# A change to a kernel

A Trainium2 kernel in raw Bass. Each change is traced through the code before it is run; then its result is given, and at the end why.

## The inputs

From the reference program:

~~~python
kernel_name = 'mk_early_fusion_d1_tok_img512_r4_7e329e'
~~~

The reference program's inputs, by name, type and shape:

~~~text
x: float32 [8, 1, 128, 128]
txt: float32 [8, 128, 128]
L0_tok_W1_w: float32 [128, 256]
L0_tok_W1_b: float32 [128]
L0_tok_W1_sw: float32 [128, 256]
L0_tok_W1_sb: float32 [128]
L0_tok_W2_w: float32 [128, 256]
L0_tok_W2_b: float32 [128]
L0_tok_W2_sw: float32 [128, 256]
L0_tok_W2_sb: float32 [128]
L0_tok_W3_w: float32 [128, 128]
L0_tok_W3_b: float32 [128]
L0_tok_eps_in1: float32 [256]
L0_tok_eps_out1: float32 [128]
L0_tok_eps_in2: float32 [256]
L0_tok_eps_out2: float32 [128]
L0_attn_Wq: float32 [128, 256]
L0_attn_bq: float32 [256]
L0_attn_Wk: float32 [128, 256]
L0_attn_bk: float32 [256]
L0_attn_Wv: float32 [128, 128]
L0_attn_bv: float32 [128]
L0_ffn_gate_w: float32 [8, 128]
L0_ffn_w1: float32 [8, 512, 128]
L0_ffn_w2: float32 [8, 128, 512]
L0_ffn_w3: float32 [8, 512, 128]
L0_ffn_sw1: float32 [512, 128]
L0_ffn_sw2: float32 [128, 512]
~~~

## The kernel

This version passes the check below. Parts that the changes do not touch are left out, as marked.

~~~python
import math
import numpy as np
import concourse.bass as bass
from concourse import mybir
from contextlib import ExitStack
B, IMG_SIDE, PATCH = 8, 128, 16
SIDE = IMG_SIDE // PATCH
N_IMG, N_TXT = SIDE * SIDE, 128
SEQ = N_IMG + N_TXT
D = 128
T = B * SEQ // 128
PAIRS = B // 2
TJ = 3
PT = TJ * 128
HEADS, DH = 8, 16
HS = 2 * HEADS
HSC = 8
LAM = 0.5
KC = PATCH * PATCH // 128
E, I = 8, 512
IC = I // 128
SLOT_TILES = (B * SEQ + E * 127) // 128
EPS = 1e-5
NPART = 3
Q_PARTS = (0, 1, 2, 0, 1, 0)
K_PARTS = (2, 1, 0, 1, 0, 0)
# ... lines 27 to 30 left out
W_COLS = dict(wq=2 * D, wk=2 * D, wv=D, w3=D, sw1=I, sw2=IC * D, gate=E)
C_COLS = dict(ident=128, tri=128, ones=128, pe=128, tile_no=SLOT_TILES, prio=E, token=T)
# ... lines 33 to 40 stand in the diff
    for name, n in cols.items():
        out[name] = slice(at, at + n)
        at += n
    return out, at
def build_kernel(nc, xT, txt, wn, npack, rows, wpack, cpack, w13, w2, out):
    F32, BF16 = mybir.dt.float32, mybir.dt.bfloat16
    I32, U32 = mybir.dt.int32, mybir.dt.uint32
    ALU, ACT, AX = mybir.AluOpType, mybir.ActivationFunctionType, mybir.AxisListType
# ... lines 49 to 55 left out
    with ctx:
        def sb(name, shape, dt=F32):
            return ctx.enter_context(nc.sbuf_tensor(name, shape, dt))
        def sem(name):
            return ctx.enter_context(nc.semaphore(name))
        bank = [ctx.enter_context(nc.psum_tensor(f"bank{i}", [128, 512], F32)) for i in range(8)]
        NST = 3
        SF = HS * PT // 2
        stacks = sb("stacks", [128, 2 * NST * 2 * SF], BF16)
# ... lines 65 to 74 stand in the diff
        rows_sb = sb("rows_sb", [128, 2, 128])
        wp_sb = sb("wp_sb", [128, WN])
        c_sb = sb("c_sb", [128, CN])
        def W(name):
            return wp_sb[:, WC[name]]
        def C(name):
            return c_sb[:, CC[name]]
# ... lines 82 to 92 left out
        bn_ = sb("bn_", [128, 2])
        bq4 = sb("bq4", [128, 2])
        peb = sb("peb", [128, 128])
        g_sb = free_q[:, 0:512]
        inner = free_q[:, 512:1024]
        gm = free_q[:, 1024:1536]
        ex = free_q[:, 1536:2048]
# ... lines 100 to 102 left out
        hn = sb("hn", [128, T, XW])
        hnT = sb("hnT", [128, T * 128])
        stats = sb("stats", [128, T, 6])
        mv = sb("mv", [128, T, 2])
# ... lines 107 to 116 stand in the diff
        mx_r = sb("mx_r", [128, TJ, HSC])
        mx_s = sb("mx_s", [128, 2, TJ, NPART, HSC], BF16)
        mx_p = sb("mx_p", [NPART * HSC, 2, PT], BF16)
        GH = TJ * HEADS // 2
        p_ring = sb("p_ring", [128, 2, GH, 2, SEQ])
        oT = sb("oT", [128, 2, 2, PT])
        rs = sb("rs", [128, TJ, HS])
        o1 = sb("o1", [128, TJ, HS, DH])
        o2 = sb("o2", [128, TJ * D])
        lg = sb("lg", [128, T, E])
        mxl = sb("mxl", [128, T])
        oh = sb("oh", [128, T, E])
        oh_b = sb("oh_b", [128, T, E], BF16)
        tri_b = sb("tri_b", [128, 128], BF16)
        ones_b = sb("ones_b", [128, 128], BF16)
# ... lines 132 to 138 left out
        rk = sb("rk", [128, T])
        rk_i = sb("rk_i", [128, T], I32)
        hi_f, lane_f, tile_f = [sb(n, [128, T]) for n in ("hi_f", "lane_f", "tile_f")]
        lane_no = sb("lane_no", [128, 128])
        lanes = sb("lanes", [128, T, 128], BF16)
# ... lines 144 to 151 left out
        et_i = sb("et_i", [128, SLOT_TILES], I32)
        empty = sb("empty", [128, HB])
        spaces = {"stack": [words, 0], "exp": [p_ring[:, :, :, :, :].rearrange("p a g s q -> p (a g s q)"), 0]}
        def carve(where, *shape):
            space, at = spaces[where]
            n = math.prod(shape)
            spaces[where][1] += n
            v = space[:, at:at + n]
# ... lines 160 to 166 stand in the diff
        gT = carve("exp", 2, I)
# ... lines 168 to 180 stand in the diff
        tok_mm = sem("tok_mm")
        gm_done = sem("gm_done")
# ... lines 183 to 189 stand in the diff
        misc_ready, misc0_ready = sem("misc_ready"), sem("misc0_ready")
# ... lines 191 to 193 left out
        split_done = [sem(f"split_done{i}") for i in range(NF)]
        part_ld = [[sem(f"part_ld{i}{c}") for c in range(2)] for i in range(NST)]
# ... lines 196 to 201 left out
        mx_evac, mx_split = sem("mx_evac"), sem("mx_split")
# ... lines 203 to 210 stand in the diff
        x_tr, x_cp, up_a, up_b, silu_done, gated, y_mm, y_cp = [sem(n) for n in (
            "x_tr", "x_cp", "up_a", "up_b", "silu_done", "gated", "y_mm", "y_cp")]
# ... lines 213 to 233 left out
        UP_BANKS, XT_BANK, Y_BANKS, RANK_BANK = ((2, 3), (4, 5)), 1, (6, 7), 1
# ... lines 235 to 250 left out
        def _(sp):
# ... lines 252 to 256 left out
            for j in range(2):
                sp.dma_start(h[:, 2 * j, :], txt[j, :, :]).then_inc(ld_txt[0], 16)
            sp.dma_start(rows_sb[:, :, :], rows.to_broadcast([128, 2, 128])).then_inc(ld_rows, 16)
            for j in range(2):
                sp.dma_start(h_txt[:, 1:PAIRS, 2 * j, :], txt_v[:, 1:PAIRS, j, :]).then_inc(ld_txt[1], 16)
            def ones_rows(b):
# ... lines 263 to 279 stand in the diff
                    sp.wait_ge(st_ready, TJ * HEADS * (p - NST + 1))
                for m, st, order in ((0, q_st[b], Q_PARTS), (1, k_st[b], K_PARTS)):
                    r = 4 * p + 2 * ch + m
                    sp.wait_ge(split_done[r % NF], r // NF + 1)
                    for j, part in enumerate(order[0:NPART]):
                        sp.dma_start(st[16 * j:16 * (j + 1), HSC * ch:HSC * (ch + 1), :].rearrange("p g t -> p (g t)"),
                                     parts[:, r % NF, part, :]).then_inc(part_ld[b][ch], 16)
            def copy_blocks(p, ch):
                b = p % NST
                sp.wait_ge(part_ld[b][ch], 16 * 2 * NPART * (p // NST + 1))
                for st, copies in ((q_st[b], Q_COPIES), (k_st[b], K_COPIES)):
                    for to, at, n in copies:
                        sp.dma_start(st[to:to + n, HSC * ch:HSC * (ch + 1), :], st[at:at + n, HSC * ch:HSC * (ch + 1), :]).then_inc(stack_ld[b][ch], 16)
# ... lines 293 to 309 stand in the diff
                if p == 2:
                    sp.wait_ge(zero_done, 1)
# ... lines 312 to 340 stand in the diff
            def link(ins):
                steps[0] += 1
                ins.then_inc(pool_step, 1)
                pool.wait_ge(pool_step, steps[0])
# ... lines 345 to 363 left out
            for r in (2, 3):
                f, pr = f_ring[:, r, :], parts[:, r, :, :]
                pool.wait_ge(r1_done, r + 1)
                pool.tensor_scalar(pr[:, 1, :], f, 1.0, 0.0, ALU.mult, ALU.add).then_inc(mid1_done, 1)
                pool.wait_ge(mid1_done, r - 1)
                pool.tensor_tensor(pr[:, 2, :], f, pr[:, 1, :], ALU.subtract).then_inc(split_done[r], 1)
                pool.wait_ge(split_done[r], 1)
# ... lines 371 to 379 stand in the diff
            def gather_rows(t):
                gather(xs[:, t, :], hb_dram, t, x_ld[t])
# ... lines 382 to 396 left out
            for i in range(NY):
                pool.wait_ge(stored[i], 16 * len(range(i, SLOT_TILES, NY)))
        @block.scalar
        def _(act):
# ... lines 401 to 408 stand in the diff
                else:
                    act.wait_ge(tr_done, copies(n))
                c = PT * (n % PAIRS)
                src = mbank(("hnT", 0, n - PAIRS)) if n >= PAIRS else bank[(5, 4)[n % 2]]
                act.activation(hnT[:, c:c + PT], src[:, 0:PT], ACT.Copy).then_inc(hnT_done, 1)
# ... lines 414 to 446 left out
            def exp(p, hd, i):
# ... lines 448 to 462 left out
            act.activation(wq_s[:, :], W("wq"), ACT.Copy, scale=DH ** -0.5).then_inc(wq_done, 1)
# ... lines 464 to 466 left out
            hi0(0)
# ... lines 468 to 481 stand in the diff
                    exp(p, hd, 0)
# ... lines 483 to 510 left out
            def silu(t):
                act.wait_ge(up_a, t + 1)
# ... lines 513 to 520 stand in the diff
            def link(ins):
                steps[0] += 1
                ins.then_inc(dve_step, 1)
                dve.wait_ge(dve_step, steps[0])
            def rsqrt_steps(y, v, u):
                yield dve.tensor_scalar(y.bitcast(I32), v.bitcast(I32), -0.5, float(0x5F3759DF), ALU.mult, ALU.add)
                for _ in range(3):
                    yield dve.tensor_tensor(u, v, y, ALU.mult)
                    yield dve.scalar_tensor_tensor(u, u, -0.5, y, ALU.mult, ALU.mult)
                    yield dve.scalar_tensor_tensor(y, u, 1.5, y, ALU.add, ALU.mult)
# ... lines 531 to 536 stand in the diff
            rsqrt(nz_y[:, :], nz_abs[:, :], nz_u[:, :])
            link(dve.tensor_tensor(noise[:, :], eps, nz_y[:, :], ALU.mult))
            dve.wait_ge(ld_c, 16)
            for m in range(2):
                dve.tensor_scalar(diag[:, m, :], ident, noise[:, 4 + m:5 + m], None, ALU.mult).then_inc(diag_done, 1)
            hj = h[:, :, :].rearrange("p (a j) d -> p a j d", j=TJ)
            def ln_stats(ts):
                for t in ts:
                    ins = dve.bn_stats(stats[:, t, :], h[:, t, :])
                link(ins)
                for t in ts:
                    ins = dve.bn_aggr(mv[:, t, :], stats[:, t, :])
                link(ins)
# ... lines 550 to 555 stand in the diff
                        .then_inc(hn_ready, 1)
            dve.wait_ge(ld_wn, 16)
            dve.wait_ge(eo_mm, 1)
            for m, wdst in enumerate((w1n, w2n)):
# ... lines 560 to 563 left out
                dve.tensor_tensor(wdst[:, :, :], wt[:, :, :], wn_sb[:, 2 * m, :, :], ALU.add).then_inc(noisy, 1)
                dve.wait_ge(noisy, m + 1)
            for m, (bb, ss) in enumerate((("b1", "sb1"), ("b2", "sb2"))):
                ins = dve.scalar_tensor_tensor(bn_[:, m:m + 1], N(ss), noise[:, 4 + m:5 + m], N(bb), ALU.mult, ALU.add)
            ins.then_inc(noisy, 1)
# ... lines 569 to 597 stand in the diff
                dve.wait_ge(hi0_done, n + 1)
                dve.scalar_tensor_tensor(f_ring[:, n, :], bank[PROJ0_BANKS[n]][:, 0:PT], bias_of(n), parts[:, n, 0, :], ALU.add, ALU.subtract)\
                    .then_inc(r1_done, 1)
            def low0(n):
                dve.wait_ge(mid0_done, n + 1)
# ... lines 603 to 618 left out
            def split_max(p, ch):
# ... lines 620 to 624 left out
                src = smax[:, p % 2, :, HSC * ch:HSC * (ch + 1)]
# ... lines 626 to 628 left out
                dve.tensor_tensor(mx_s[:, ch, :, 2, :], mx_r[:, :, :], mx_s[:, ch, :, 1, :], ALU.subtract).then_inc(mx_split, 1)
            def out_tile(p, n):
                item = ("out", p, n)
                j = LAST_OUT[n] if p == PAIRS - 1 else n
# ... lines 633 to 640 stand in the diff
                dve.wait_ge(out_read, TJ * (p + 1))
# ... lines 642 to 648 stand in the diff
                hnj = hn[:, :, :].rearrange("p (a j) x -> p a j x", j=TJ)
                link(dve.tensor_copy(hn[:, :, D], C("token")))
                dve.tensor_scalar(hnj[:, :, 0, D], hnj[:, :, 0, D], float(N_IMG), None, ALU.add)
# ... lines 652 to 654 left out
                dve.wait_ge(lane_mm, 1)
                dve.tensor_copy(lane_no[:, :], bank[RANK_BANK][:, 384:512]).then_inc(lane_no_done, 1)
# ... lines 657 to 679 left out
            rest0(0)
# ... lines 681 to 698 stand in the diff
                if (a + 1) % GH == 0:
                    split_max(0, a // GH)
            for p in range(PAIRS):
                for hd in range(HEADS):
# ... lines 703 to 709 left out
                    if hd == 0 and p == PAIRS - 1:
                        token_ids()
                        ln_scale(0, 6)
                    if hd >= 5 and p >= 1:
                        out_tile(p - 1, hd - 5)
# ... lines 715 to 743 stand in the diff
            link(dve.tensor_copy(tiles_e[:, :], cnt_i[:, :]))
# ... lines 745 to 749 left out
            link(dve.tensor_tensor(tile_oh[:, :, :], C("tile_no").rearrange("p (a n) -> p a n", a=1).to_broadcast([128, T, SLOT_TILES]),
# ... lines 751 to 756 stand in the diff
            link(dve.tensor_scalar(et_f[:, :], et_f[:, :], E - 1.0, None, ALU.min))
            dve.tensor_copy(et_i[:, :], et_f[:, :]).then_inc(et_done, 1)
# ... lines 759 to 798 left out
        def _(pe):
            pe.wait_ge(ld_c, 16)
            pe.wait_ge(diag_done, 2)
            for m in range(2):
# ... lines 803 to 809 stand in the diff
                    ins = pe.matmul(bank[2 * i + m][:, 0:n], (w1n, w2n)[m][:, kc, :], x_sb[:, kc, c], start=(kc == 0), stop=(kc == KC - 1))
                ins.then_inc(tok_mm, 1)
# ... lines 812 to 825 stand in the diff
                    wait_bank(("hnT", 0, n - PAIRS))
                dst = mbank(("hnT", 0, n - PAIRS)) if n >= PAIRS else bank[(5, 4)[n % 2]]
                for i in range(TJ):
                    ins = pe.transpose(dst[:, 128 * i:128 * (i + 1)], hn[:, TJ * (n % PAIRS) + i, 0:D], ident)
                ins.then_inc(misc_ready if n >= PAIRS else tr_done, 1)
# ... lines 831 to 840 left out
            def proj0(n, img):
# ... lines 842 to 846 left out
                dst, src = [v[:, 1, :] if img else v[:, 0:TJ:2, :] for v in tok]
# ... lines 848 to 856 left out
            def proj(p, n):
                tok = slice(PT * p, PT * (p + 1))
                pe.wait_ge(hnT_done, copies(p))
                item = ("proj", p, n)
                wait_bank(item)
                if n < 4:
                    pe.matmul(mbank(item)[:, 0:PT], weight_of(n), hnT[:, tok], start=True, stop=True).then_inc(misc_ready, 1)
                    return
                for j in range(TJ):
                    ins = pe.matmul(mbank(item)[:, 128 * j:128 * (j + 1)], hnT[:, PT * p + 128 * j:PT * p + 128 * (j + 1)], W("wv"), start=True, stop=True)
                ins.then_inc(misc_ready, 1)
# ... lines 868 to 892 left out
            def score_t(p, hd, i):
                g = TJ * (HEADS * p + hd) + i
                j = ORDER[i]
                if g % GH == 0:
# ... lines 897 to 903 stand in the diff
                    for r0, rn, bb in batches(j):
# ... lines 905 to 907 left out
                ins.then_inc(st_ready, 1)
# ... lines 909 to 934 left out
            def lane_numbers():
                pe.wait_ge(s_max, TJ * HEADS * PAIRS)
                pe.matmul(bank[RANK_BANK][:, 384:512], ones_b[:, :], tri_b[:, :], start=True, stop=True).then_inc(lane_mm, 1)
            def logits(t0, t1):
# ... lines 939 to 945 stand in the diff
                pe.wait_ge(hnT_done, copies(PAIRS + (4 * tc + 3) // TJ))
                if k == 0:
                    pe.wait_ge(s_max, TJ * HEADS * PAIRS)
                elif k < 3:
                    pe.wait_ge(exp_done, TJ * HEADS * PAIRS)
                elif k < 5:
                    pe.wait_ge(av_free[k - 3], 2 * PAIRS)
                else:
# ... lines 954 to 971 stand in the diff
            def sh_out(tc):
                pe.wait_ge(sh_act, IC * (tc + 1))
                if tc == 0:
                    pe.wait_ge(out_read, TJ * PAIRS)
                elif tc == 1:
                    pe.wait_ge(hnT_done, copies(PAIRS + 3))
                else:
                    pe.wait_ge(sh_act, 3 * IC)
                for i in range(4):
                    for ic in range(IC):
                        ins = pe.matmul(bank[SY_BANKS[tc]][:, 128 * i:128 * (i + 1)], a_sh[:, tc, ic, 128 * i:128 * (i + 1)],
                                        W("sw2")[:, D * ic:D * (ic + 1)], start=(ic == 0), stop=(ic == IC - 1))
                ins.then_inc(sh_y, 1)
# ... lines 985 to 994 left out
# ... lines 995 to 1007 stand in the diff
# ... lines 1008 to 1025 left out
                    if hd in (4, 5, 6) and p >= 1:
# ... lines 1027 to 1035 stand in the diff
            out_rows(PAIRS - 1, 0)
# ... lines 1037 to 1058 stand in the diff
                if t >= 1:
                    pe.wait_ge(x_cp, t)
# ... lines 1061 to 1079 stand in the diff
                elif t == 0:
# ... lines 1081 to 1089 stand in the diff
                up(t, 0)
# ... lines 1091 to 1099 stand in the diff
    f32 = np.float32
# ... lines 1101 to 1113 left out
    w13 = np.stack([g("ffn_w1").transpose(0, 2, 1), g("ffn_w3").transpose(0, 2, 1)], axis=2)
    w2 = g("ffn_w2").transpose(0, 2, 1).reshape(E, IC, 128, D).transpose(0, 2, 1, 3)
# ... lines 1116 to 1119 left out
    c = dict(token=np.arange(B * SEQ, dtype=f32).reshape(T, 128).T, ident=np.eye(128, dtype=f32), tri=np.triu(np.ones((128, 128), f32), 1), ones=np.ones((128, 128), f32),
             pe=np.concatenate([pe, pe]), tile_no=np.tile(np.arange(SLOT_TILES, dtype=f32), (128, 1)),
             prio=np.tile(np.arange(E, 0, -1).astype(f32), (128, 1)))
# ... lines 1123 to 1137 left out
~~~

## The check

Each version is built for the chip and then run in the instruction-level simulator with its race detector on. The run must end, and the outputs must be finite and agree with the reference within bounds. A version can fail by a data race, a semaphore race, a deadlock, NaN or inf, wrong values, a read of memory that it has not written, or a refusal by the build. The simulator fills memory that was never written with NaN and refuses most reads of bytes that still belong to an earlier tile.

## Change 1, to the kernel above

~~~diff
--- before.py
+++ after.py
@@ -33,8 +33,11 @@
 XW = D + 1
 HB = XW + D
 NSEP = 3
+T_EARLY, T_POOL = 6, 10
 NO_TOKEN = 4096.0
-GROUPS = (slice(0, 2 * N_IMG), slice(2 * N_IMG, B * N_IMG))
+GROUPS = (slice(0, 2 * N_IMG), slice(2 * N_IMG, 4 * N_IMG), slice(4 * N_IMG, B * N_IMG))
+REST = slice(2 * N_IMG, B * N_IMG)
+LN_FIRST, LN_TEXT, LN_LAST = (3, 4, 5), (6, 8, 9, 11), (7, 10)
 N_COLS = dict(ei1=KC, ei2=KC, eo1=1, eo2=1, b1=1, sb1=1, b2=1, sb2=1, bq=2, bk=2)
 def columns(cols):
     at, out = 0, {}
@@ -65,10 +68,10 @@
         words = stacks[:, :].bitcast(F32)
         free_q = words[:, 4 * SF:5 * SF]
         free_k = words[:, 5 * SF:6 * SF]
-        NW = 4
-        assert NW * (2 * I + IC * D) <= 2 * SF
-        w13_sb = words[:, 2 * SF:2 * SF + NW * 2 * I].rearrange("p (b m i) -> p b m i", b=NW, m=2)
-        w2_sb = words[:, 2 * SF + NW * 2 * I:2 * SF + NW * (2 * I + IC * D)].rearrange("p (b c d) -> p b c d", b=NW, c=IC)
+        WSET = 2 * SF
+        assert E * 2 * I + E * IC * D == 2 * WSET and 6 * 2 * I == WSET
+        w13_sb = words[:, WSET:WSET + E * 2 * I].rearrange("p (e m i) -> p e m i", e=E, m=2)
+        w2_sb = words[:, WSET + E * 2 * I:3 * WSET].rearrange("p (e c d) -> p e c d", e=E, c=IC)
         x_sb = free_k[:, 0:1024].rearrange("p (c t) -> p c t", c=KC)
         wn_sb = free_k[:, 1024:2048].rearrange("p (m c n) -> p m c n", m=4, c=KC)
         np_sb = sb("np_sb", [128, NN])
@@ -107,10 +110,15 @@
         ve = sb("ve", [128, T])
         rstd = sb("rstd", [128, T])
         ln_u = sb("ln_u", [128, T])
+        ln_b = sb("ln_b", [128, T])
         NF = 4
+        NW = 3
         f_ring = sb("f_ring", [128, NF, PT])
         r1, r1v = sb("r1", [128, PT]), sb("r1v", [128, PT])
         parts = sb("parts", [128, NF, NPART, PT], BF16)
+        part_words = parts[:, :, :, :].rearrange("p n s t -> p (n s t)").bitcast(F32)
+        w13_now = [v.rearrange("p (m i) -> p m i", m=2) for v in (part_words[:, 0:2 * I], part_words[:, 2 * I:4 * I],
+                                                                   f_ring[:, :, :].rearrange("p n t -> p (n t)")[:, 0:2 * I])]
         q_st, k_st = [[stacks[:, (2 * i + m) * 2 * SF:(2 * i + m + 1) * 2 * SF].rearrange("p (g t) -> p g t", g=HS) for i in range(NST)] for m in range(2)]
         vaug = sb("vaug", [128, T, HEADS, 32])
         smax = sb("smax", [128, 2, TJ, HS])
@@ -160,7 +168,7 @@
             names = "abc"[:len(shape)]
             return v.rearrange(f"p ({' '.join(names)}) -> p {' '.join(names)}", **dict(zip(names, shape)))
         a_sh = carve("stack", 3, IC, 512)
-        xs = words[:, 4 * SF:4 * SF + SLOT_TILES * HB].rearrange("p (t x) -> p t x", t=SLOT_TILES)
+        xs = carve("exp", SLOT_TILES, HB)
         NXT = 3
         xsT = carve("exp", NXT, D)
         sA = carve("exp", 2, I)
@@ -168,13 +176,13 @@
         NY = 4
         y_sb = carve("exp", NY, D)
         AHEAD = 6
-        assert spaces["stack"][1] <= 2 * SF
+        assert spaces["stack"][1] <= 2 * SF and spaces["exp"][1] <= 2 * GH * 2 * SEQ
         ld_x, ld_wn, ld_rows, ld_wp, ld_c, ld_np = [sem(f"ld_{n}") for n in ("x", "wn", "rows", "wp", "c", "np")]
         ld_txt = [sem("ld_txt0"), sem("ld_txt1")]
         cast_done = sem("cast_done")
         wq_done = sem("wq_done")
         hi0_done, r1_done, mid0_done, mid1_done = [sem(n) for n in ("hi0_done", "r1_done", "mid0_done", "mid1_done")]
-        w_ld = [sem(f"w_ld{i}") for i in range(NW)]
+        w_ld, w_cp = sem("w_ld"), sem("w_cp")
         dve_step, pool_step = sem("dve_step"), sem("pool_step")
         diag_done, eo_mm = sem("diag_done"), sem("eo_mm")
         noisy = sem("noisy")
@@ -183,7 +191,8 @@
         ex_done = sem("ex_done")
         act_done = sem("act_done")
         h_mm = sem("h_mm")
-        hn_ready = sem("hn_ready")
+        hn_ready, hn_act = sem("hn_ready"), sem("hn_act")
+        lnb_done = sem("lnb_done")
         tr_done = sem("tr_done")
         hnT_done = sem("hnT_done")
         bq_done = sem("bq_done")
@@ -203,8 +212,8 @@
         st_ready, exp_done = sem("st_ready"), sem("exp_done")
         av_done, av_free = sem("av_done"), [sem("av_free0"), sem("av_free1")]
         lg_mm, oh_done, rank_mm, et_done = [sem(n) for n in ("lg_mm", "oh_done", "rank_mm", "et_done")]
-        lane_mm, lane_no_done, lane_done, lanes_done, tile_done, inv_mm = [sem(n) for n in (
-            "lane_mm", "lane_no_done", "lane_done", "lanes_done", "tile_done", "inv_mm")]
+        lane_mm, lane_no_done, lane_done, lanes_pool, lanes_dve, tile_done, inv_mm = [sem(n) for n in (
+            "lane_mm", "lane_no_done", "lane_done", "lanes_pool", "lanes_dve", "tile_done", "inv_mm")]
         zero_done, rows_st = sem("zero_done"), sem("rows_st")
         sh_mm, sh_act, sh_y, sh_add = [sem(n) for n in ("sh_mm", "sh_act", "sh_y", "sh_add")]
         x_ld = [sem(f"x_ld{i}") for i in range(SLOT_TILES)]
@@ -263,17 +272,15 @@
                 v = k_st[b][SROWS:SROWS + NPART, :, :].rearrange("p g t -> p (g t)").rearrange("p (a c) -> p a c", c=128)
                 o = ones_b[SROWS:SROWS + NPART, :].rearrange("p (a c) -> p a c", a=1).to_broadcast([NPART, HS * PT // 128, 128])
                 sp.dma_start(v, o).then_inc(ones_done, 16)
-            def gather_pair0(ch):
-                for part, done, at in ((0, hi0_done, 2 * ch), (1, (mid0_done, mid1_done)[ch], 0), (2, None, 0)):
+            def gather_pair0():
+                for part in range(NPART):
                     for m, st, order in ((0, q_st[0], Q_PARTS), (1, k_st[0], K_PARTS)):
-                        r = 2 * ch + m
                         if part < 2:
-                            sp.wait_ge(done, at + m + 1)
+                            sp.wait_ge((hi0_done, mid0_done)[part], m + 1)
                         else:
-                            sp.wait_ge(split_done[r], 1)
+                            sp.wait_ge(split_done[m], 1)
                         j = order.index(part)
-                        sp.dma_start(st[16 * j:16 * (j + 1), HSC * ch:HSC * (ch + 1), :].rearrange("p g t -> p (g t)"),
-                                     parts[:, r, part, :]).then_inc(part_ld[0][ch], 16)
+                        sp.dma_start(st[16 * j:16 * (j + 1), 0:HSC, :].rearrange("p g t -> p (g t)"), parts[:, m, part, :]).then_inc(part_ld[0][0], 16)
             def gather_parts(p, ch):
                 b = p % NST
                 if p >= NST:
@@ -293,17 +300,12 @@
             sp.wait_ge(cast_done, CASTS)
             ones_rows(0)
             ones_rows(1)
-            gather_pair0(0)
-            gather_pair0(1)
+            gather_pair0()
             copy_blocks(0, 0)
-            sp.wait_ge(h_mm, 2)
+            copy_blocks(0, 1)
+            sp.wait_ge(h_mm, 3)
             ones_rows(2)
-            gather_parts(1, 0)
-            copy_blocks(0, 1)
-            gather_parts(1, 1)
-            copy_blocks(1, 0)
-            copy_blocks(1, 1)
-            for p in range(2, PAIRS):
+            for p in range(1, PAIRS):
                 for ch in range(2):
                     gather_parts(p, ch)
                     copy_blocks(p, ch)
@@ -312,29 +314,28 @@
                     sp.dma_start(hx_dram[0:1, :], empty[0:1, 0:XW]).then_inc(rows_st, 16)
                     sp.dma_start(hb_dram[0:1, :], empty[0:1, :]).then_inc(rows_st, 16)
                     sp.dma_start(base_dram[0:1, :], empty[0:1, 0:D]).then_inc(rows_st, 16)
-            sp.wait_ge(st_ready, TJ * HEADS * (PAIRS - 1))
-            def load_expert(t):
-                if t >= NW:
-                    sp.wait_ge(y_mm, t - NW + 1)
-                e = sp.value_load(et_i[0:1, t:t + 1], min_val=0, max_val=E - 1)
-                sp.dma_start(w13_sb[:, t % NW, :, :], w13[bass.ds(e, 1), :, :, :].rearrange("a p m i -> p (a m) i")).then_inc(w_ld[t % NW], 16)
-                sp.dma_start(w2_sb[:, t % NW, :, :], w2[bass.ds(e, 1), :, :, :].rearrange("a p c d -> p (a c) d")).then_inc(w_ld[t % NW], 16)
+            for e in range(6):
+                sp.wait_ge(st_ready, TJ * HEADS * 2 + 3 * e)
+                sp.dma_start(w13_sb[:, e, :, :], w13[e, :, :, :]).then_inc(w_ld, 16)
+            for e in range(6, E):
+                sp.wait_ge(st_ready, TJ * HEADS * 3 + 3 * (e - 6))
+                sp.dma_start(w13_sb[:, e, :, :], w13[e, :, :, :]).then_inc(w_ld, 16)
+            def load_down(e):
+                sp.dma_start(w2_sb[:, e:e + 2, :, :], w2[e:e + 2, :, :, :].rearrange("e p c d -> p e c d")).then_inc(w_ld, 16)
             hx_v = hx_dram[1:B * SEQ + 1, :].rearrange("(t p) x -> p t x", p=128)
             hb_v = hb_dram[1:B * SEQ + 1, :].rearrange("(t p) x -> p t x", p=128)
             base_v = base_dram[1:B * SEQ + 1, :].rearrange("(t p) d -> p t d", p=128)
+            for e in range(0, E, 2):
+                sp.wait_ge(st_ready, TJ * HEADS * 3 + 6 + 3 * (e // 2))
+                load_down(e)
             for a, b in ((0, 6), (6, 9), (9, 12)):
-                sp.wait_ge(hn_ready, T + b)
+                sp.wait_ge(hn_ready, 2 * TJ + b)
                 sp.dma_start(hx_v[:, a:b, :], hn[:, a:b, :]).then_inc(rows_st, 16)
                 sp.dma_start(hb_v[:, a:b, 0:XW], hn[:, a:b, :]).then_inc(rows_st, 16)
-            sp.wait_ge(et_done, 1)
-            for t in range(2):
-                load_expert(t)
             for tc in range(3):
                 sp.wait_ge(sh_add, tc + 1)
                 sp.dma_start(base_v[:, 4 * tc:4 * tc + 4, :], h[:, 4 * tc:4 * tc + 4, :]).then_inc(base_st, 16)
                 sp.dma_start(hb_v[:, 4 * tc:4 * tc + 4, XW:HB], h[:, 4 * tc:4 * tc + 4, :]).then_inc(base_st, 16)
-            for t in range(2, SLOT_TILES):
-                load_expert(t)
         @block.gpsimd
         def _(pool):
             steps = [0]
@@ -371,9 +372,9 @@
             for r in range(4, 4 * PAIRS):
                 split(r)
             pool.wait_ge(lane_no_done, 1)
-            pool.wait_ge(lane_done, 1)
-            for t in range(T):
-                pool.tensor_scalar(lanes[:, t, :], lane_no[:, :], lane_f[:, t:t + 1], None, ALU.is_equal).then_inc(lanes_done, 1)
+            for t in range(T_POOL):
+                pool.wait_ge(lane_done, 1 if t < T_EARLY else 2)
+                pool.tensor_scalar(lanes[:, t, :], lane_no[:, :], lane_f[:, t:t + 1], None, ALU.is_equal).then_inc(lanes_pool, 1)
             def gather(dst, src, t, done):
                 pool.indirect_dma_start(out=dst, out_offset=None, in_=src, in_offset=bass.IndirectOffsetOnAxis(ap=id_u[:, t:t + 1], axis=0),
                                         bounds_check=B * SEQ, oob_is_err=False).then_inc(done, 16)
@@ -401,8 +402,21 @@
             act.dma_start(x_sb, xT).then_inc(ld_x, 16)
             act.dma_start(wp_sb[:, :], wpack).then_inc(ld_wp, 16)
             def exp_gate(i):
+                c = (GROUPS[0], REST)[i]
                 act.wait_ge(gm_done, i + 1)
-                act.activation(ex[:, GROUPS[i]], gm[:, GROUPS[i]], ACT.Exp).then_inc(ex_done, 1)
+                act.activation(ex[:, c], gm[:, c], ACT.Exp).then_inc(ex_done, 1)
+            def gather_second(part):
+                for m, st, order in ((0, q_st[0], Q_PARTS), (1, k_st[0], K_PARTS)):
+                    if part < 2:
+                        act.wait_ge((hi0_done, mid1_done)[part], (3, 1)[part] + m)
+                    else:
+                        act.wait_ge(split_done[2 + m], 1)
+                    j = order.index(part)
+                    act.dma_start(st[16 * j:16 * (j + 1), HSC:HS, :].rearrange("p g t -> p (g t)"), parts[:, 2 + m, part, :]).then_inc(part_ld[0][1], 16)
+            def normalise(ts, k):
+                act.wait_ge(lnb_done, k)
+                for t in ts:
+                    act.activation(hn[:, t, 0:D], h[:, t, :], ACT.Identity, bias=ln_b[:, t:t + 1], scale=rstd[:, t:t + 1]).then_inc(hn_act, 1)
             def copy_hnT(n):
                 if n >= PAIRS:
                     act.wait_ge(misc_ready, misc_no[("hnT", 0, n - PAIRS)] + 1)
@@ -468,14 +482,19 @@
             hi0(1)
             mid0(0)
             mid0(1)
-            exp_gate(1)
             hi0(2)
             hi0(3)
-            for n in range(1, PAIRS):
-                copy_hnT(n)
+            exp_gate(1)
+            for part in range(NPART):
+                gather_second(part)
+            normalise(LN_TEXT, 1)
+            copy_hnT(1)
             for n in range(4):
                 evac_proj(1, n)
+            normalise(LN_LAST, 2)
             evac_max(0, 0)
+            copy_hnT(2)
+            copy_hnT(3)
             for p in range(PAIRS):
                 for hd in range(HEADS):
                     half = 2 * p + hd // 4
@@ -513,8 +532,20 @@
                 if t >= 2:
                     act.wait_ge(gated, t - 1)
                 act.activation(sA[:, t % 2, :], bank[UP_BANKS[0][t % 2]][:, :], ACT.Silu).then_inc(silu_done, 1)
+            def take_weights(t):
+                if t >= NW:
+                    act.wait_ge(up_b, t - NW + 1)
+                e = act.value_load(et_i[0:1, t:t + 1], min_val=0, max_val=E - 1)
+                act.activation(w13_now[t % NW].rearrange("p m i -> p (m i)"), w13_sb[:, bass.ds(e, 1), :, :].rearrange("p a m i -> p (a m i)"), ACT.Copy)\
+                    .then_inc(w_cp, 1)
+            act.wait_ge(w_ld, 16 * 12)
+            act.wait_ge(et_done, 1)
+            take_weights(0)
+            take_weights(1)
             for t in range(SLOT_TILES):
                 silu(t)
+                if t + 2 < SLOT_TILES:
+                    take_weights(t + 2)
         @block.vector
         def _(dve):
             steps = [0]
@@ -531,6 +562,7 @@
             def rsqrt(y, v, u):
                 for ins in rsqrt_steps(y, v, u):
                     link(ins)
+            link(dve.memset(mv[:, :, :], 1.0))
             dve.wait_ge(ld_np, 16)
             eps = np_sb[:, 0:6]
             link(dve.tensor_scalar(nz_abs[:, :].bitcast(U32), eps.bitcast(U32), 0x7FFFFFFF, None, ALU.bitwise_and))
@@ -550,6 +582,8 @@
             def ln_rstd(sl):
                 link(dve.tensor_scalar(ve[:, sl], mv[:, sl, 1], EPS, None, ALU.add))
                 rsqrt(rstd[:, sl], ve[:, sl], ln_u[:, sl])
+            def ln_bias(sl):
+                dve.scalar_tensor_tensor(ln_b[:, sl], mv[:, sl, 0], -1.0, rstd[:, sl], ALU.mult, ALU.mult).then_inc(lnb_done, 1)
             def ln_apply(ts):
                 for t in ts:
                     dve.tensor_scalar(hn[:, t, 0:D], h[:, t, :], mv[:, t, 0:1], rstd[:, t:t + 1], ALU.subtract, ALU.mult)\
@@ -569,29 +603,35 @@
             dve.tensor_scalar(bq4[:, :], N("bq"), DH ** -0.5, None, ALU.mult).then_inc(bq_done, 1)
             dve.wait_ge(noisy, 3)
             def gate_in(i):
-                c, n = GROUPS[i], GROUPS[i].stop - GROUPS[i].start
+                c = (GROUPS[0], REST)[i]
+                n = c.stop - c.start
                 dve.wait_ge(tok_mm, 2 * i + 1)
                 dve.tensor_scalar(gm[:, c], bank[2 * i][:, 0:n], bn_[:, 0:1], 20.0, ALU.add, ALU.min).then_inc(gm_done, 1)
+            def tok_bank(i, m):
+                at = GROUPS[i].start - (REST.start if i else 0)
+                return bank[2 * (i > 0) + m][:, at:at + GROUPS[i].stop - GROUPS[i].start]
             def inner_in(i):
-                c, n = GROUPS[i], GROUPS[i].stop - GROUPS[i].start
-                dve.wait_ge(tok_mm, 2 * i + 2)
-                link(dve.tensor_scalar(inner[:, c], bank[2 * i + 1][:, 0:n], bn_[:, 1:2], None, ALU.add))
+                c = GROUPS[i]
+                dve.wait_ge(tok_mm, 4 if i else 2)
+                link(dve.tensor_scalar(inner[:, c], tok_bank(i, 1), bn_[:, 1:2], None, ALU.add))
             def mish_a(i):
-                c, n = GROUPS[i], GROUPS[i].stop - GROUPS[i].start
-                dve.wait_ge(ex_done, i + 1)
+                c = GROUPS[i]
+                dve.wait_ge(ex_done, 2 if i else 1)
                 link(dve.scalar_tensor_tensor(mu[:, c], ex[:, c], 2.0, ex[:, c], ALU.add, ALU.mult))
                 link(dve.tensor_scalar(mr[:, c], mu[:, c], 2.0, None, ALU.add))
-                dve.scalar_tensor_tensor(inner[:, c], bank[2 * i][:, 0:n], bn_[:, 0:1], inner[:, c], ALU.add, ALU.mult)
+                dve.scalar_tensor_tensor(inner[:, c], tok_bank(i, 0), bn_[:, 0:1], inner[:, c], ALU.add, ALU.mult)
             def mish_b(i):
                 c = GROUPS[i]
                 link(dve.reciprocal(ex[:, c], mr[:, c]))
                 link(dve.tensor_tensor(mu[:, c], mu[:, c], ex[:, c], ALU.mult))
                 dve.tensor_tensor(g_sb[:, c], mu[:, c], inner[:, c], ALU.mult).then_inc(act_done, 1)
             def image_tokens(i):
-                a, n = ((0, 1), 1) if i == 0 else ((1, PAIRS), PAIRS - 1)
+                a0, n = ((0, 1), (1, 1), (2, PAIRS - 2))[i]
                 dve.wait_ge(h_mm, i + 1)
                 pb = peb[:, :].rearrange("p (a d) -> p a d", a=1).to_broadcast([128, n, D])
-                link(dve.tensor_tensor(hj[:, a[0]:a[1], 1, :], bank[4 + i][:, 0:n * D].rearrange("p (a d) -> p a d", a=n), pb, ALU.add))
+                src = bank[4] if i == 0 else bank[5]
+                at = D * (i == 2)
+                link(dve.tensor_tensor(hj[:, a0:a0 + n, 1, :], src[:, at:at + n * D].rearrange("p (a d) -> p a d", a=n), pb, ALU.add))
             def bias_of(n):
                 return N("bk")[:, n // 2:n // 2 + 1] if n % 2 else bq4[:, n // 2:n // 2 + 1]
             def rest0(n):
@@ -633,8 +673,6 @@
                 dve.wait_ge(misc_ready, misc_no[item] + 1)
                 v = mbank(item)[:, :].rearrange("p (a c) -> p a c", c=32)
                 link(dve.reciprocal(rs[:, j, :], v[:, :, DH]))
-                rv = rs[:, j, :].rearrange("p (a s b) -> p a s b", s=2, b=4)
-                link(dve.tensor_scalar(rv[:, :, 1, :], rv[:, :, 1, :], -LAM, None, ALU.mult))
                 dve.tensor_tensor(o1[:, j, :, :], v[:, :, 0:DH], rs[:, j, :].rearrange("p (a c) -> p a c", c=1).to_broadcast([128, HS, DH]), ALU.mult)\
                     .then_inc(out_read, 1)
             def out_join(p):
@@ -642,7 +680,7 @@
                 ov = o1[:, :, :, :].rearrange("p j (a s b) d -> p (j a) s (b d)", s=2, b=4)
                 hp = h[:, TJ * p:TJ * (p + 1), :].rearrange("p j (a x) -> p (j a) x", a=2)
                 o2v = o2[:, :].rearrange("p (a x) -> p a x", a=2 * TJ)
-                link(dve.tensor_tensor(o2v, ov[:, :, 0, :], ov[:, :, 1, :], ALU.add))
+                link(dve.scalar_tensor_tensor(o2v, ov[:, :, 1, :], -LAM, ov[:, :, 0, :], ALU.mult, ALU.add))
                 link(dve.tensor_tensor(hp, hp, o2v, ALU.add))
                 ln_stats(range(TJ * p, TJ * (p + 1)))
             def token_ids():
@@ -681,18 +719,28 @@
             rest0(1)
             low0(0)
             low0(1)
+            rest0(2)
+            rest0(3)
             inner_in(1)
             mish_a(1)
             mish_b(1)
-            rest0(2)
-            rest0(3)
             dve.wait_ge(ld_txt[1], 32)
+            ln_stats((3, 5) + LN_TEXT)
             image_tokens(1)
-            ln_stats(range(TJ, T))
+            ln_stats((4,))
             ln_rstd(slice(TJ, T))
-            ln_apply(range(TJ, T))
+            ln_apply(LN_FIRST)
+            ln_bias(slice(TJ, T))
             take_v(0)
+            inner_in(2)
+            mish_a(2)
+            mish_b(2)
             for a in range(TJ * HEADS):
+                if a == GH:
+                    image_tokens(2)
+                    ln_stats(LN_LAST)
+                    ln_rstd(slice(7, 11, 3))
+                    ln_bias(slice(7, 11, 3))
                 if a == GH + 1:
                     take_v(1)
                 row_max(0, a // TJ, a % TJ)
@@ -715,29 +763,40 @@
                 if p >= 1:
                     out_join(p - 1)
             ln_scale(6, 9)
+            def choose(i):
+                dve.wait_ge(lg_mm, i + 1)
+                sl = (slice(0, T_EARLY), slice(T_EARLY, T))[i]
+                n = sl.stop - sl.start
+                def wide(ap):
+                    return ap.rearrange("p (t a) -> p t a", a=1).to_broadcast([128, n, E])
+                lgv = bank[RANK_BANK][:, E * sl.start:E * sl.stop].rearrange("p (t e) -> p t e", e=E)
+                prio = C("prio").rearrange("p (a e) -> p a e", a=1).to_broadcast([128, n, E])
+                link(dve.tensor_reduce(mxl[:, sl], lgv, AX.X, ALU.max))
+                link(dve.tensor_tensor(oh[:, sl, :], lgv, wide(mxl[:, sl]), ALU.is_ge))
+                link(dve.tensor_tensor(oh[:, sl, :], oh[:, sl, :], prio, ALU.mult))
+                link(dve.tensor_reduce(mxl[:, sl], oh[:, sl, :], AX.X, ALU.max))
+                link(dve.tensor_tensor(oh[:, sl, :], oh[:, sl, :], wide(mxl[:, sl]), ALU.is_equal))
+                dve.tensor_copy(oh_b[:, sl, :], oh[:, sl, :]).then_inc(oh_done, 1)
+            def lane_of(i):
+                dve.wait_ge(rank_mm, i + 1)
+                sl = (slice(0, T_EARLY), slice(T_EARLY, T))[i]
+                rankv = bank[RANK_BANK][:, 128 + E * sl.start:128 + E * sl.stop].rearrange("p (t e) -> p t e", e=E)
+                link(dve.tensor_tensor(lg[:, sl, :], rankv, oh[:, sl, :], ALU.mult))
+                link(dve.tensor_reduce(rk[:, sl], lg[:, sl, :], AX.X, ALU.add))
+                link(dve.tensor_copy(rk_i[:, sl], rk[:, sl]))
+                link(dve.tensor_scalar(rk_i[:, sl], rk_i[:, sl], 7, None, ALU.arith_shift_right))
+                link(dve.tensor_copy(hi_f[:, sl], rk_i[:, sl]))
+                dve.scalar_tensor_tensor(lane_f[:, sl], hi_f[:, sl], -128.0, rk[:, sl], ALU.mult, ALU.add).then_inc(lane_done, 1)
+            choose(0)
             for j in range(TJ):
                 out_tile(PAIRS - 1, j)
             out_join(PAIRS - 1)
             ln_scale(9, 12)
-            dve.wait_ge(lg_mm, 1)
-            link(dve.tensor_copy(lg[:, :, :], bank[RANK_BANK][:, 0:T * E].rearrange("p (t e) -> p t e", e=E)))
-            link(dve.tensor_reduce(mxl[:, :], lg[:, :, :], AX.X, ALU.max))
-            def wide(ap):
-                return ap.rearrange("p (t a) -> p t a", a=1).to_broadcast([128, T, E])
+            lane_of(0)
+            choose(1)
+            lane_of(1)
             def over_tiles(ap):
                 return ap.rearrange("p (a e) -> p a e", a=1).to_broadcast([128, T, E])
-            link(dve.tensor_tensor(oh[:, :, :], lg[:, :, :], wide(mxl[:, :]), ALU.is_ge))
-            link(dve.tensor_tensor(oh[:, :, :], oh[:, :, :], over_tiles(C("prio")), ALU.mult))
-            link(dve.tensor_reduce(mxl[:, :], oh[:, :, :], AX.X, ALU.max))
-            link(dve.tensor_tensor(oh[:, :, :], oh[:, :, :], wide(mxl[:, :]), ALU.is_equal))
-            dve.tensor_copy(oh_b[:, :, :], oh[:, :, :]).then_inc(oh_done, 1)
-            dve.wait_ge(rank_mm, 1)
-            link(dve.tensor_tensor(lg[:, :, :], bank[RANK_BANK][:, 128:128 + T * E].rearrange("p (t e) -> p t e", e=E), oh[:, :, :], ALU.mult))
-            link(dve.tensor_reduce(rk[:, :], lg[:, :, :], AX.X, ALU.add))
-            link(dve.tensor_copy(rk_i[:, :], rk[:, :]))
-            link(dve.tensor_scalar(rk_i[:, :], rk_i[:, :], 7, None, ALU.arith_shift_right))
-            link(dve.tensor_copy(hi_f[:, :], rk_i[:, :]))
-            dve.scalar_tensor_tensor(lane_f[:, :], hi_f[:, :], -128.0, rk[:, :], ALU.mult, ALU.add).then_inc(lane_done, 1)
             link(dve.tensor_reduce(cnt[:, :], bank[RANK_BANK][:, 256:256 + T * E].rearrange("p (t e) -> p e t", e=E), AX.X, ALU.add))
             link(dve.tensor_scalar(cnt_i[:, :], cnt[:, :], 127.0, None, ALU.add))
             link(dve.tensor_scalar(cnt_i[:, :], cnt_i[:, :], 7, None, ALU.arith_shift_right))
@@ -751,6 +810,9 @@
                                    tile_f[:, :].rearrange("p (t a) -> p t a", a=1).to_broadcast([128, T, SLOT_TILES]), ALU.is_equal))
             dve.tensor_tensor(tile_v[:, :, :, :], tile_oh[:, :, :].rearrange("p t (a n) -> p t a n", a=1).to_broadcast([128, T, 2, SLOT_TILES]),
                               vals[:, :, :].rearrange("p t (v a) -> p t v a", a=1).to_broadcast([128, T, 2, SLOT_TILES]), ALU.mult).then_inc(tile_done, 1)
+            dve.wait_ge(lane_done, 2)
+            for t in range(T_POOL, T):
+                dve.tensor_scalar(lanes[:, t, :], lane_no[:, :], lane_f[:, t:t + 1], None, ALU.is_equal).then_inc(lanes_dve, 1)
             link(dve.tensor_tensor(cmp[:, :, :], incl[:, :].rearrange("p (a e) -> p a e", a=1).to_broadcast([128, SLOT_TILES, E]),
                                    C("tile_no").rearrange("p (t a) -> p t a", a=1).to_broadcast([128, SLOT_TILES, E]), ALU.is_le))
             link(dve.tensor_reduce(et_f[:, :], cmp[:, :, :], AX.X, ALU.add))
@@ -803,7 +865,8 @@
                 ins = pe.matmul(bank[6][:, 128 * m:128 * (m + 1)], C("ones"), diag[:, m, :], start=True, stop=True)
             ins.then_inc(eo_mm, 1)
             def gates(i, m):
-                c, n = GROUPS[i], GROUPS[i].stop - GROUPS[i].start
+                c = (GROUPS[0], REST)[i]
+                n = c.stop - c.start
                 pe.wait_ge(ld_x, 16)
                 pe.wait_ge(noisy, m + 1)
                 for kc in range(KC):
@@ -812,14 +875,18 @@
             def image_tokens(i):
                 pe.wait_ge(act_done, i + 1)
                 pe.wait_ge(ld_wp, 16)
-                for a in range(PAIRS - 1 if i else 1):
-                    at = GROUPS[i].start + 128 * a
-                    ins = pe.matmul(bank[4 + i][:, D * a:D * (a + 1)], g_sb[:, at:at + 128], W("w3"), start=True, stop=True)
+                for a in ((0,), (1,), range(2, PAIRS))[i]:
+                    dst = bank[5][:, D * (a - 1):D * a] if i else bank[4][:, 0:D]
+                    ins = pe.matmul(dst, g_sb[:, 128 * a:128 * (a + 1)], W("w3"), start=True, stop=True)
                 ins.then_inc(h_mm, 1)
             def transposes(n):
-                pe.wait_ge(hn_ready, TJ * (n + 1))
                 if n == 1:
+                    pe.wait_ge(hn_ready, 2 * TJ)
                     pe.wait_ge(hnT_done, 2)
+                elif n < PAIRS:
+                    pe.wait_ge(hn_act, len(LN_TEXT) + n - 1)
+                else:
+                    pe.wait_ge(hn_ready, TJ * (n - PAIRS + 3))
                 if n == 3:
                     pe.wait_ge(hnT_done, copies(n - 2))
                 if n >= PAIRS:
@@ -897,7 +964,7 @@
                     pe.wait_ge(max_ld[p % NST][hd // 4], 16 * (p // NST + 1))
                     pe.wait_ge(ones_done, 16 * NST)
                 if g == 0:
-                    pe.wait_ge(act_done, 2)
+                    pe.wait_ge(act_done, 3)
                 if g >= 2:
                     pe.wait_ge(exp_done, g - 1)
                 for s in range(2):
@@ -939,7 +1006,7 @@
                 pe.wait_ge(hnT_done, copies(PAIRS + (t1 - 1) // TJ))
                 for t in range(t0, t1):
                     ins = pe.matmul(bank[RANK_BANK][:, E * t:E * (t + 1)], hnT[:, 128 * t:128 * (t + 1)], W("gate"), start=True, stop=True)
-                if t1 == T:
+                if t1 in (T_EARLY, T):
                     ins.then_inc(lg_mm, 1)
             def sh_hidden(k):
                 tc, ic = divmod(k, IC)
@@ -954,18 +1021,22 @@
                     pe.wait_ge(sh_act, k - 4)
                 pe.matmul(bank[SH_BANKS[k % 5]][:, :], W("sw1")[:, 128 * ic:128 * (ic + 1)], hnT[:, 512 * tc:512 * (tc + 1)], start=True, stop=True)\
                     .then_inc(sh_mm, 1)
-            def ranks():
-                pe.wait_ge(oh_done, 1)
+            def ranks(i):
+                pe.wait_ge(oh_done, i + 1)
+                c0, c1 = ((0, E * T_EARLY), (E * T_EARLY, E * T))[i]
                 rank = bank[RANK_BANK][:, 128:128 + T * E]
                 ohv = oh_b[:, :, :].rearrange("p t e -> p (t e)")
-                pe.matmul(rank, tri_b[:, :], ohv, start=True, stop=False)
-                for u in range(1, T):
-                    pe.matmul(rank[:, E * u:T * E], ones_b[:, :], ohv[:, 0:E * (T - u)], start=False, stop=(u == T - 1))
-                pe.matmul(bank[RANK_BANK][:, 256:256 + T * E], ones_b[:, :], ohv, start=True, stop=True).then_inc(rank_mm, 1)
+                last = c1 // E - 1
+                for u in range(last + 1):
+                    a = max(c0, E * u)
+                    ins = pe.matmul(rank[:, a:c1], (ones_b if u else tri_b)[:, :], ohv[:, a - E * u:c1 - E * u], start=(u == 0), stop=(u == last))
+                if i == 1:
+                    ins = pe.matmul(bank[RANK_BANK][:, 256:256 + T * E], ones_b[:, :], ohv, start=True, stop=True)
+                ins.then_inc(rank_mm, 1)
             def inverse():
                 pe.wait_ge(tile_done, 1)
                 for t in range(T):
-                    pe.wait_ge(lanes_done, t + 1)
+                    pe.wait_ge(*((lanes_pool, t + 1) if t < T_POOL else (lanes_dve, t - T_POOL + 1)))
                     ins = pe.matmul(bank[RANK_BANK][:, 384:384 + 2 * SLOT_TILES], lanes[:, t, :], tile_v[:, t, :, :].rearrange("p v n -> p (v n)"),
                                     start=(t == 0), stop=(t == T - 1))
                 ins.then_inc(inv_mm, 1)
@@ -995,13 +1066,17 @@
             gates(1, 1)
             proj(0, 4)
             image_tokens(1)
-            for n in range(1, PAIRS):
-                transposes(n)
+            transposes(1)
+            proj(1, 0)
             for g in range(TJ * HEADS):
-                if g in (2, 4, 7, 9, 13):
-                    proj(1, (2, 4, 7, 9, 13).index(g))
+                if g in (1, 3, 5, 8):
+                    proj(1, (1, 3, 5, 8).index(g) + 1)
+                if g == 4:
+                    image_tokens(2)
                 if g == GH + 3:
                     max_rows(0, 0)
+                if g in (18, 21):
+                    transposes((g - 12) // 3)
                 score(0, g // TJ, g % TJ)
             for p in range(PAIRS):
                 for hd in range(HEADS):
@@ -1027,9 +1102,10 @@
                         out_rows(p - 1, hd - 4)
                     if p == PAIRS - 1 and hd == 0:
                         lane_numbers()
+                    if p == PAIRS - 1 and hd == 5:
+                        logits(0, T_EARLY)
                     if p == PAIRS - 1 and hd == 6:
                         sh_hidden(0)
-            logits(0, 6)
             for u in range(3):
                 weigh(2 * PAIRS - 1, u)
             sh_hidden(1)
@@ -1037,22 +1113,22 @@
             transposes(PAIRS + 2)
             out_rows(PAIRS - 1, 1)
             out_rows(PAIRS - 1, 2)
+            ranks(0)
             sh_hidden(2)
             logits(6, 9)
             for k in (3, 4, 5):
                 sh_hidden(k)
+            sh_out(0)
             transposes(PAIRS + 3)
             sh_hidden(6)
-            sh_hidden(7)
             logits(9, T)
-            sh_hidden(8)
-            sh_hidden(9)
-            ranks()
+            for k in (7, 8, 9):
+                sh_hidden(k)
+            ranks(1)
             sh_hidden(10)
             sh_hidden(11)
-            sh_out(0)
+            sh_out(1)
             inverse()
-            sh_out(1)
             sh_out(2)
             def turn_x(t):
                 pe.wait_ge(x_ld[t], 16)
@@ -1061,19 +1137,20 @@
                 else:
                     pe.wait_ge(id_done, 1)
                 pe.transpose(bank[XT_BANK][:, 0:D], xs[:, t, 0:D], ident).then_inc(x_tr, 1)
+            def expert_of(t):
+                return pe.value_load(et_i[0:1, t:t + 1], min_val=0, max_val=E - 1)
             def up(t, m):
                 pe.wait_ge(x_cp, t + 1)
-                if m == 0:
-                    pe.wait_ge(w_ld[t % NW], 16 * 2 * (t // NW + 1))
+                pe.wait_ge(w_cp, t + 1)
                 if m == 0 and t >= 2:
                     pe.wait_ge(silu_done, t - 1)
                 if m == 1 and t >= 2:
                     pe.wait_ge(gated, t - 1)
                 for c in range(IC):
-                    ins = pe.matmul(bank[UP_BANKS[m][t % 2]][:, 128 * c:128 * (c + 1)], w13_sb[:, t % NW, m, 128 * c:128 * (c + 1)],
+                    ins = pe.matmul(bank[UP_BANKS[m][t % 2]][:, 128 * c:128 * (c + 1)], w13_now[t % NW][:, m, 128 * c:128 * (c + 1)],
                                     xsT[:, t % NXT, :], start=True, stop=True)
                 ins.then_inc(up_b if m else up_a, 1)
-            def down(t):
+            def down(t, e):
                 pe.wait_ge(gated, t + 1)
                 if t >= 2:
                     pe.wait_ge(y_cp, t - 1)
@@ -1081,9 +1158,12 @@
                     pe.wait_ge(sh_add, 2)
                 for c in range(IC):
                     ins = pe.matmul(bank[Y_BANKS[t % 2]][:, 0:D], gT[:, t % 2, 128 * c:128 * (c + 1)],
-                                    w2_sb[:, t % NW, c, :], start=(c == 0), stop=(c == IC - 1))
+                                    w2_sb[:, bass.ds(e, 1), c, :].rearrange("p a d -> p (a d)"), start=(c == 0), stop=(c == IC - 1))
                 ins.then_inc(y_mm, 1)
             pe.wait_ge(sh_act, 3 * IC)
+            pe.wait_ge(w_ld, 16 * 12)
+            pe.wait_ge(et_done, 1)
+            e, prev = expert_of(0), None
             turn_x(0)
             turn_x(1)
             for t in range(SLOT_TILES):
@@ -1091,9 +1171,11 @@
                 if t + 2 < SLOT_TILES:
                     turn_x(t + 2)
                 up(t, 1)
+                nxt = expert_of(t + 1) if t + 1 < SLOT_TILES else None
                 if t >= 1:
-                    down(t - 1)
-            down(SLOT_TILES - 1)
+                    down(t - 1, prev)
+                e, prev = nxt, e
+            down(SLOT_TILES - 1, prev)
 def layouts(inputs):
     a = {k: np.ascontiguousarray(v) for k, v in inputs.items()}
     g = lambda n: a["L0_" + n]
~~~

### Trace

1. Hunks in order.
   - Constants: three `GROUPS`, `REST`, LN tile sets, `T_EARLY, T_POOL = 6, 10`.
   - `w13_sb`/`w2_sb` hold all 8 experts. `w13_now` reuses `parts` and `f_ring`. `xs` moves to `p_ring`.
   - Semaphores: single `w_ld`; new `w_cp`, `hn_act`, `lnb_done`, `lanes_pool`, `lanes_dve`.
   - SP: pair 0 gather split with ACT, static expert loads, `hn_ready` counts lowered.
   - Pool: ten `lanes`.
   - ACT: `gather_second`, `normalise`, `take_weights`.
   - DVE: `mv` memset, `ln_bias`, third group on banks 2, 3 and 5, `choose`, `lane_of`, -LAM moved to `out_join`.
   - PE: third `image_tokens`, later `transposes`, split `ranks`, reordered tail, `value_load`.

2. Space. SF = 16*384/2 = 3072, so `words` has 18432 words and WSET = 6144. `w13_sb` takes 8192 and `w2_sb` 4096, together 12288 = 2*WSET; 6*1024 = 6144 also holds. SLOT_TILES = 2552//128 = 19 and HB = 257, so `xs` needs 4883. With xsT 384, sA 1024, gT 1024 and y 512 the sum is 7827, under `p_ring`'s 9216. `parts` has 2304 words for 2048, and `f_ring` 1536 for 1024. Both asserts hold.

3. Do expert loads overwrite live stacks? Experts 0 to 5 fill stack 1, which pair 1 uses. `TJ * HEADS * 2 + 3 * e` starts at 48, when pairs 0 and 1 are scored, and ends at 63. Experts 6 and 7 and all of w2 lie in stack 2; their waits are 72, 75 and 78 to 87, after pair 2 and below the final 96. The early buffers there finish before `sp.wait_ge(h_mm, 3)`. Twelve DMAs give 192, and `16 * 12` asks for the full total.

4. Weights ring. `take_weights(3)` waits `up_b` 1, the last read of slot 0; `take_weights(18)` waits 16, which is `up(15, 1)`, the previous user of slot 0. PE waits `w_cp, t + 1`. ACT issues copies 0 and 1, then `silu(0)`, then copy 2: `up(0,0)` needs only copy 0, so no cycle. The last old `parts` readers are DMAs counted in `part_ld` before the scores, and old `f_ring` readers end in `split_done`; both precede `w_ld` being full. Both `value_load`s follow `et_done`. The register-addressed moving operand stays within its partition; the Trainium skill does not say whether a matmul may take one.

5. Pair 0 gather. SP gives `part_ld[0][0]` six DMAs and ACT gives `part_ld[0][1]` six, each reaching the 96 that `copy_blocks` wants. ACT waits hi0_done 3 and 4, mid1_done 1 and 2, then `split_done[2]`, `[3]`. Pool needs `r1_done` 3 and 4, from `rest0(2)` and `rest0(3)`, which need only hi0 already issued on ACT. DVE now runs these before `mish_a(1)`, and `exp_gate(1)` precedes the gather. The visible chain is acyclic.

6. Third token group. REST is 128:512, 384 columns. `tok_bank(2, m)` starts at 128 and ends at 384, matching. PE writes bank 5 at 128:384 and DVE reads `at = 128`, n = 2. PE's write waits `act_done` 3, issued by DVE after its linked read of bank 5 for group 1. `transposes(2)` reuses bank 5 only after `hn_act` 5, hence after `ln_bias` follows the group 2 read. Could row-max scores overwrite banks 2 and 3 early? Their bank lines are left out. `score_t` at g == 0 waits `act_done` 3, and `lane_numbers` waits on all row maxima before bank 1, which fits row-max on other banks; no printed line shows a conflict.

7. LayerNorm. `ln_rstd(slice(TJ, T))` covers tiles 7 and 10 before their statistics; `dve.memset(mv[:, :, :], 1.0)` supplies finite values. The later `slice(7, 11, 3)` rewrites exactly 7 and 10, whilst ACT may be reading 6, 8, 9 and 11: disjoint words. The bias -mean*rstd matches the subtraction. `hn_act` gives 4 for text, then 5 and 6, fitting transposes 2 and 3. `hn_ready` is 3+3 = 6, so `2 * TJ + b` and `TJ * (n - PAIRS + 3)` = 9 for n = 4 are right.

8. Order for pair 1. PE's `proj(1, 0)` waits on `copy_hnT(1)`, which follows `normalise(LN_TEXT, 1)`, fed by DVE before `take_v(0)`. `normalise(LN_LAST, 2)` needs DVE at a == 12, which needs `h_mm` 3 from PE g == 4. `evac_max` then needs g == 15, and copies 2 and 3 need g == 18 and 21. Each points backwards. SP waits `h_mm` 3 only after both `copy_blocks(0, ...)`, so scores are fed.

9. Ranks. `ranks(0)`: c1 = 48, u = 0..5. `ranks(1)`: columns 48:96, u = 0 reads 48:96, u = 1 reads 40:88, u = 7 writes 56:96 from 0:40, u = 11 writes 88:96 from 0:8. The first matmul covers all columns, so accumulation is right. Counts come only in the second call, before `rank_mm` 2. `choose` has one PSUM tensor input per operation. The `lanes` waits add up: ten from Pool, two from DVE.

10. Is bank 1 shared unsafely? `choose(0)` finishes before `ranks(0)` through `oh_done`, and `logits(6, 9)` comes after. `lane_of(0)` reads columns 128:176 after `rank_mm` 1, and nothing printed orders it against `logits(6, 9)` or `logits(9, T)`, writing 48:96. The bytes are disjoint. The Trainium skill's PSUM page says a TensorE write and a VectorE read in one bank and quadrant collide only if simultaneous. `logits(9, T)` follows `ln_scale(9, 12)`, a transpose and an ACT copy, while the single PSUM read in `lane_of(0)` follows `ln_scale` directly. `logits(6, 9)` has inputs well before the DVE tail ends. Overlap is possible formally but unlikely, leaving this place open.

11. Tail. `logits(0, T_EARLY)` at hd 5 needs two hnT copies; where their transposes stand is left out. `sh_out(0)` waits all 12 `out_read`, which depend on `out_rows` already issued; `sh_out(1)` keeps its `hnT_done` wait, so its bank and the first likely differ. ACT's order of shared gelus against the last copy is left out.

12. `out_join` applies -LAM to the s = 1 half, the half scaled before, so values agree. `xs` over `p_ring` is gathered after the inverse matmuls, later on PE than every `weigh`; matmuls finish in program order.

13. No certain fault was found. The riskiest new access is `lane_of(0)` in bank 1 beside later logits; disjoint columns and the dependency distance of step 10 make it likely to run clean, though a strict bank-level detector would report a race. Unseen ACT ordering is the second risk. The forecast is a pass with moderate confidence.

Verdict before the run: it passes the check (chance of passing: 62 in 100).

### Result

The version failed with a data race.

~~~text
PsumBankConflict: PSUM bank conflict (core 0): DVE READ(bank1) and the earlier PE WRITE(bank1) both use PSUM bank 1, partitions 0-31, and nothing orders them: the earlier instruction is PE instruction #798 and engine DVE is only synchronized with PE instructions through #794.
Prior Instruction I-3668 :  PE Matmult out=[dt.float32@bank1_set+64:[[512, 128], [1, 8]]] in=[dt.float32@wp_sb_set+1792:[[1800, 128], [1, 8]], dt.float32@hnT_set+1024:[[1536, 128], [1, 128]]] start_tensor_calc=True stop_tensor_calc=True tile_size=(128, 128) tile_position=(0, 0) 
Current Instruction I-2143 : DVE TensorTensor wait:S[rank_mm]>=1 out=[dt.float32@lg_set:[[96, 128], [1, 48]]] in=[dt.float32@bank1_set+128:[[512, 128], [1, 48]], dt.float32@oh_set:[[96, 128], [1, 48]]] op=AluOpType.mult  update:S[dve_step]++1
~~~

## Trying a fix

Step 10 found this place: the DVE read at `bank1_set+128` is the product in `lane_of(0)`, PE #798 at `+64` is tile 8 of `logits(6, 9)`. `rank_mm` 1 covers PE only through #794. Later bank 1 logits must wait for `lane_done` 1, `logits(9, T)` included.

~~~diff
--- before.py
+++ after.py
@@ -1116,5 +1116,4 @@
             ranks(0)
             sh_hidden(2)
-            logits(6, 9)
             for k in (3, 4, 5):
                 sh_hidden(k)
@@ -1122,5 +1121,6 @@
             transposes(PAIRS + 3)
             sh_hidden(6)
-            logits(9, T)
+            pe.wait_ge(lane_done, 1)
+            logits(T_EARLY, T)
             for k in (7, 8, 9):
                 sh_hidden(k)
~~~

The linked bank read in `lane_of(0)` precedes `lane_done` 1, so all six later logits follow it. `lane_of(0)` needs only `ranks(0)` and output rows already issued, so no cycle shows. The second `lane_done` increment follows `lg_mm` 2 and cannot disturb the wait. `lg_mm` still counts two. The left-out tail, shared banks and register-addressed weights could hold a second fault that this one hid. Chance of passing: 77 in 100.

The patched version passed the check.

The pass confirms that `lane_done` 1 supplies the missing order, in the simulator, as the patched version was not run on a chip. It cures the fault. Given up is the freedom of the logits of tiles 6 to 8 to run beside the tail of VectorE's work: they now stand after `sh_hidden(6)` and behind the wait. The need of the move itself is not proven.

## Why change 1 failed

The Trainium skill's PSUM page sets the rule: guard PSUM by bank and quadrant, not by address, so accesses by two engines need an order even at disjoint columns.

Before the change one `lg_mm` covered all logits, and the next bank 1 write that the printed lines show after the rank reads, `inverse()`, waits for `tile_done`.

A run on the chip could go wrong too: the page reports an error and wrong data when such accesses coincide.

The trace in hindsight. Step 10 noted that "nothing printed orders it against `logits(6, 9)` or `logits(9, T)`", and then let it go as "possible formally but unlikely". Step 13 counted "disjoint columns" in favour of a clean run, but columns decide nothing within one bank and quadrant. Likelihood of overlap is also no order; the check's race detector asks for a semaphore path.

Step 10's remark that `logits(6, 9)` "has inputs well before the DVE tail ends" showed that PE could reach that write without DVE reaching `lane_of(0)`. No printed PE wait before it needs an increment that DVE gives after the read: the wait in `ranks(0)` for `oh_done` 1 is met by `choose(0)`, before the read.

In the patched version one wait stands before all logits of tiles 6 to 11, so both calls that step 10 named are covered. The column ranges of step 9 hold.

To carry over. When a change splits a phase that shares one PSUM bank between PE and VectorE, list every PE write to that bank issued after the signal VectorE waits for, and require a semaphore path that orders each one touching a quadrant VectorE reads either before or after that read, whatever the columns. The same holds for any two of PE, VectorE and ScalarE.
